# A change to a kernel

A Trainium2 kernel in raw Bass. Each change is traced through the code before it is run; then its result is given, and at the end why.

## The inputs

From the reference program:

~~~python
kernel_name = 'mk_xattn_ffn_d2_seqx_r4_1f1418'
~~~

The reference program's inputs, by name, type and shape:

~~~text
x: float32 [8, 256, 512]
ctx_2048: float32 [8, 256, 512]
mask_BxS2_ff1: float32 [8, 256]
L0_xattn_Wq: float32 [512, 512]
L0_xattn_bq: float32 [512]
L0_xattn_Wk: float32 [512, 512]
L0_xattn_bk: float32 [512]
L0_xattn_Wv: float32 [512, 512]
L0_xattn_bv: float32 [512]
L0_xattn_Wqf: float32 [64, 32]
L0_xattn_Wkf: float32 [64, 32]
L0_xattn_Wo: float32 [512, 512]
L0_xattn_bo: float32 [512]
L0_ffn_w_gate: float32 [1664, 512]
L0_ffn_w_up: float32 [1664, 512]
L0_ffn_w_down: float32 [512, 1664]
L1_xattn_wq: float32 [512, 2048]
L1_xattn_wk: float32 [512, 512]
L1_xattn_wv: float32 [512, 512]
L1_xattn_wo: float32 [2048, 512]
L1_xattn_wk_ctx: float32 [512, 512]
L1_xattn_wv_ctx: float32 [512, 512]
L1_xattn_q_norm_w: float32 [128]
L1_xattn_k_norm_w: float32 [128]
L1_ffn_gate_w: float32 [2048, 512]
L1_ffn_gate_b: float32 [2048]
L1_ffn_val_w: float32 [2048, 512]
L1_ffn_val_b: float32 [2048]
L1_ffn_out_w: float32 [512, 2048]
L1_ffn_out_b: float32 [512]
~~~

## The kernel

This version passes the check below. Parts that the changes do not touch are left out, as marked.

~~~python
# ... lines 1 to 4 stand in the diff
F32R = mybir.dt.float32r
BF16 = mybir.dt.bfloat16
ALU = mybir.AluOpType
ACT = mybir.ActivationFunctionType
AX = mybir.AxisListType
P = 128
B, S, D = 8, 256, 512
TB = S // P
NT = B * TB
KC = D // P
H0, HD0, FD = 16, 32, 64
PAIRS = H0 // 2
HW = HD0 + 1
# ... lines 18 to 23 stand in the diff
def f32(ap):
    return ap.bitcast(F32)
def flat(t3):
    return t3[:, :, :].rearrange("p a b -> p (a b)")
# ... lines 28 to 35 left out
class Tensors:
    def __init__(self, nc, ctx, phase):
        self.nc, self.ctx, self.phase, self.semaphores = nc, ctx, phase, []
    def sb(self, name, shape, dt=F32):
        return self.ctx.enter_context(self.nc.sbuf_tensor(f"{self.phase}_{name}", shape, dt))
    def pair(self, name, shape):
        return self.sb(name + "_hi", shape, F32R), self.sb(name + "_lo", shape, F32R)
    def ps(self, name, shape, dt=F32):
        return self.ctx.enter_context(self.nc.psum_tensor(f"{self.phase}_{name}", shape, dt))
    def sem(self, name):
        self.semaphores.append(self.nc.alloc_semaphore(f"{self.phase}_{name}"))
        return self.semaphores[-1]
    def sems(self, prefix, names):
        return {n: self.sem(f"{prefix}_{n}") for n in names.split()}
def end_phase(nc, t):
    nc.clear_and_free_semaphores(t.semaphores)
# ... lines 52 to 58 stand in the diff
    NST = 4
    stage = t.sb("stage", [P, NST, 2 * D])
# ... lines 61 to 67 left out
    x_ln = t.sb("x_ln", [P, TB, D])
    x_res = t.sb("x_res", [P, TB, D])
# ... lines 70 to 74 left out
    xn = t.sb("xn", [P, TB, D])
# ... lines 76 to 83 left out
    rden = t.sb("rden", [P, TB, H0])
# ... lines 85 to 90 stand in the diff
    loaded = t.sems("loaded", "const feat x ctx res mask " + " ".join(f"stage{i}" for i in range(NST)))
    init_done, half_ready, feat_zero = t.sem("init_done"), t.sem("half_ready"), t.sem("feat_zero")
    split_hi, split_lo = t.sem("split_hi"), t.sem("split_lo")
    ln_stats, ln_mom, ln_var, ln_rstd, xn_ready = (t.sem(n) for n in ("ln_stats", "ln_mom", "ln_var", "ln_rstd", "xn_ready"))
    den_done, rden_done, res_ready, stored = (t.sem(n) for n in ("den_done", "rden_done", "res_ready", "stored"))
    weights = [(d["WkT"], wk), (d["WqT"], wq), (d["WvT"], wv), (d["WoT"], wo)]
    NCH = 2 * len(weights)
    ready = {"k": 2, "q": 4, "v": 6, "o": 8}
    x_b = d["x"].rearrange("(b t p) n -> b p t n", p=P, t=TB)
    xw_b = d["xw"].rearrange("(b t p) n -> b p t n", p=P, t=TB)
# ... lines 101 to 108 stand in the diff
        return k < B, k > 0, k + 1 < B
    with nc.Block() as block:
        @block.sync
        def _(sp):
            sp.dma_start(x_ln[:, :, :], x_b[0]).then_inc(loaded["x"], 16)
            sp.dma_start(ctx_raw[:, :, :], d["ctxT"][0]).then_inc(loaded["ctx"], 16)
            for c in range(NCH):
# ... lines 116 to 127 left out
                src = weights[c // 2][0][:, (c % 2) * 2 * D:(c % 2 + 1) * 2 * D]
# ... lines 129 to 134 stand in the diff
                    sp.wait_ge(done["ctx"], b + 1)
                    sp.dma_start(ctx_raw[:, :, :], d["ctxT"][b + 1]).then_inc(loaded["ctx"], 16)
                    sp.wait_ge(done["kf"], 2 * (b + 1))
                    sp.dma_start(mask_b[:, :], d["mask"][b + 1]).then_inc(loaded["mask"], 16)
                if back:
                    sp.wait_ge(done["y"], b)
                    sp.dma_start(xw_b[b - 1], y[:, :, :]).then_inc(stored, 16)
# ... lines 142 to 147 stand in the diff
            def transposes(ps, rows):
# ... lines 149 to 186 left out
            def turn(b, k):
                front, back, _ = parts(k)
                if front:
# ... lines 190 to 195 stand in the diff
                        pe.wait_ge(done["qfb"], b)
# ... lines 197 to 243 left out
        def _(act):
# ... lines 245 to 256 left out
            def turn(b, k):
                front, back, prep = parts(k)
                if back:
# ... lines 260 to 262 left out
                    for h in range(2):
                        src = per_bank(area[2])[64 * h:64 * h + 64].rearrange("p k (r c) -> p k r c", r=4)
# ... lines 265 to 268 left out
                if front:
# ... lines 270 to 278 left out
                        act.wait_ge(full["kf1"], b)
# ... lines 280 to 285 stand in the diff
                    act.wait_ge(full["qT"], b + 1)
# ... lines 287 to 291 left out
                if back:
                    act.wait_ge(full["oT"], b)
# ... lines 294 to 299 stand in the diff
                    act.wait_ge(full["qfa"], b + 1)
# ... lines 301 to 305 left out
            run(act, turn)
# ... lines 307 to 312 stand in the diff
            def rstd_of(b):
                pool.wait_ge(ln_mom, b + 1)
                pool.tensor_tensor(var[:, :], moments[:, :, 1], eps[:, :], ALU.add).then_inc(ln_var, 1)
# ... lines 316 to 329 left out
            def turn(b, k):
                front, _, prep = parts(k)
                if prep:
                    rstd_of(b + 1)
                    ctx_lo(b + 1)
                if front:
                    res_bias(b)
            run(pool, turn)
        @block.vector
        def _(dve):
# ... lines 340 to 368 left out
            def lo_part(step, dst, ps, n):
                dve.wait_ge(hi[step], n)
# ... lines 371 to 376 stand in the diff
                        for c in range(ready["k"], NCH):
                            weight_lo(c)
                if back:
                    for tt in range(TB):
                        heads = per_bank(area[2 + tt]).rearrange("p k (h c) -> p k h c", c=HW)
                        dve.wait_ge(full[f"o{tt}"], b)
                        if tt == 0 and k > 1:
                            dve.wait_ge(full["oT"], b - 1)
                        dve.tensor_scalar(den[:, tt, :].rearrange("p (k h) -> p k h", k=2), heads[:, :, :, HD0], 1e-8, None, ALU.add).then_inc(den_done, 1)
                        dve.wait_ge(den_done, 2 * b + tt - 1)
                        dve.reciprocal(rden[:, tt, :], den[:, tt, :]).then_inc(rden_done, 1)
                        dve.wait_ge(rden_done, 2 * b + tt - 1)
                        dve.tensor_tensor(o_rows[:, tt, :].rearrange("p (k h e) -> p k h e", k=2, e=HD0), heads[:, :, :, 0:HD0],
                                          rden[:, tt, :].rearrange("p (k h) -> p k h", k=2).unsqueeze(3).broadcast_to([P, 2, 8, HD0]),
# ... lines 391 to 396 stand in the diff
                    dve.wait_ge(loaded["mask"], 16 * (b + 1))
                    if back:
                        dve.wait_ge(full["kv"], b)
                    for tt, a in ((0, 3), (1, 1)):
                        dve.wait_ge(full[f"kf{tt}"], b + 1)
# ... lines 402 to 407 stand in the diff
                    if k > 1:
# ... lines 409 to 414 stand in the diff
                        ins = dve.tensor_tensor(v[:, tt, :, 0:HD0], area[0][:, tt * D:tt * D + D].rearrange("p (h e) -> p h e", e=HD0),
                                                bv[:, :].rearrange("p (h e) -> p h e", e=HD0), ALU.add)
# ... lines 417 to 440 stand in the diff
    half, eps, magic = (consts[:, i:i + 1] for i in range(3))
    carrier = t.sb("carrier", [P, 1])
    if biased:
        gate_b, up_b, down_b = t.sb("gate_b", [P, width]), t.sb("up_b", [P, width]), t.sb("down_b", [P, D])
    x_ln, x_res, xn, xq_f = (t.sb(n, [P, D]) for n in ("x_ln", "x_res", "xn", "xq_f"))
    xq = t.sb("xq", [P, D], BF16)
    xqT = t.sb("xqT", [P, KC, P], BF16)
# ... lines 448 to 450 left out
    gate, h = t.sb("gate", [P, width]), t.sb("h", [P, width])
    up = t.sb("up", [P, width]) if biased else None
    h_max, h_top, h_step, h_inv, h_dq = t.sb("h_max", [P, 2]), *(t.sb(n, [P, 1]) for n in ("h_top", "h_step", "h_inv", "h_dq"))
    hq = t.sb("hq", [P, width], BF16)
    hqT = t.sb("hqT", [P, HC, P], BF16)
    y = t.sb("y", [P, D])
    if not biased:
        y_stats, y_moments, y_var, y_rstd = t.sb("y_stats", [P, 6]), t.sb("y_moments", [P, 2]), t.sb("y_var", [P, 1]), t.sb("y_rstd", [P, 1])
# ... lines 459 to 477 stand in the diff
        with eng.Fori(3, NT - 2) as n:
            tile(n, 3)
        for n in range(NT - 2, NT + (1 if biased else 2)):
            tile(n, n)
    def parts(k):
        return k < NT, 1 <= k <= NT, not biased and k >= 2, k + 1 < NT, k + 2 < NT
# ... lines 484 to 500 stand in the diff
                    sp.wait_ge(ln["xn"], n + 2)
                    sp.dma_start(x_ln[:, :], x_t[n + 2]).then_inc(loaded["x"], 16)
                if late:
                    sp.wait_ge(done["ynT"], n - 1)
                    sp.dma_start(d["xnT"][n - 2], ynT[:, :, :]).then_inc(storedT, 16)
                if mid:
                    sp.wait_ge(done["y"], n)
                    sp.dma_start(out_t[n - 1], y[:, :]).then_inc(stored, 16)
                if front:
                    sp.dma_start(x_res[:, :], x_t[n]).then_inc(loaded["res"], 16)
            run(sp, tile)
            sp.wait_ge(stored, 16 * NT)
            if not biased:
# ... lines 514 to 526 stand in the diff
                for c in range(KC):
                    mm = pe.transpose(area[2][:, :].bitcast(BF16)[:, c * P:c * P + P], xq[:, c * P:c * P + P], ident_b[:, :])
                mm.then_inc(full["xqT"], 1)
            x_T(0)
            def tile(n, k):
# ... lines 532 to 539 stand in the diff
                        for w, a, name in ((w_gate, 0, "gate"), (w_up, 1, "up")):
                            if a == 1 and half_no == 0 and k > 0:
                                pe.wait_ge(done["up"], 2 * n)
                                if k > 1:
# ... lines 544 to 549 stand in the diff
                                    mm = pe.matmul(area[2 * half_no + a][:, q * 512:q * 512 + Q4], xqT[:, c, :],
# ... lines 551 to 564 left out
                if late:
                    pe.wait_ge(lny["yn"], n - 1)
                    if front:
                        pe.wait_ge(done["up"], 2 * n + 2)
                    else:
                        pe.wait_ge(done["ynT"], n - 2)
                    for c in range(KC):
                        mm = pe.transpose(area[3][:, c * P:c * P + P], yn[:, c * P:c * P + P], ident[:, :])
# ... lines 573 to 579 stand in the diff
                    else:
# ... lines 581 to 587 left out
        def halves(ps):
            return ps[:, :].rearrange("p (k c) -> p k c", k=2)[:, :, 0:Q4]
        def hid(tensor, half_no):
# ... lines 591 to 604 stand in the diff
                act.wait_ge(ln["inv"], n + 1)
                if k > 0:
                    act.wait_ge(ln["xq"], n)
                act.activation(xq_f[:, :], xn[:, :], ACT.Identity, bias=magic, scale=x_inv[:, :]).then_inc(ln["xq_f"], 1)
            def evict_xT(n):
                act.wait_ge(full["xqT"], n + 1)
# ... lines 611 to 614 left out
            def tile(n, k):
                front, mid, late, next_x, prep = parts(k)
# ... lines 617 to 642 left out
                if front:
                    act.wait_ge(hs["inv"], n + 1)
                    for half_no in range(2):
                        act.activation(hid(h, half_no), hid(h, half_no), ACT.Identity, bias=magic, scale=h_inv[:, :]).then_inc(hs["hq_f"], 1)
# ... lines 647 to 649 left out
        @block.gpsimd
# ... lines 651 to 658 stand in the diff
                pool.wait_ge(chain["var"], n)
                pool.tensor_tensor(r[:, :], v[:, :], half, ALU.pow).then_inc(chain["rstd"], 1)
            def round_x(n, k):
                pool.wait_ge(ln["xq_f"], n + 1)
                if k > 0:
                    pool.wait_ge(full["xqT"], n)
# ... lines 665 to 670 left out
            def tile(n, k):
                front, mid, late, _, prep = parts(k)
# ... lines 673 to 681 left out
                if front:
                    for half_no in range(2):
# ... lines 684 to 686 left out
                        pool.tensor_tensor(hid(hq, half_no), hid(h, half_no), magic.unsqueeze(2).broadcast_to([P, 2, Q4]),
                                           ALU.subtract).then_inc(hs["hq"], 1)
                if prep:
                    round_x(n + 2, 2)
                if mid and not biased:
                    rstd_of(lny, y_moments, y_var, y_rstd, n)
# ... lines 693 to 715 stand in the diff
                dve.memset(carrier[:, :], 0.0)
                dve.bn_aggr(mom[:, :], st[:, :]).then_inc(chain["mom"], 1)
            def normalise(chain, dst, src, mom, r, n):
                dve.wait_ge(chain["rstd"], n)
                dve.tensor_scalar(dst[:, :], src[:, :], mom[:, 0:1], r[:, :], ALU.subtract, ALU.mult)\
                   .then_inc(chain["xn" if chain is ln else "yn"], 1)
# ... lines 722 to 724 left out
            def x_scale(n, k):
# ... lines 726 to 729 left out
                dve.tensor_reduce(x_max[:, :], xn[:, :], AX.X, ALU.max, apply_absolute_value=True).then_inc(ln["max"], 1)
                dve.wait_ge(ln["max"], n + 1)
                if k > 0:
                    dve.wait_ge(ln["dq"], n)
                dve.tensor_scalar(x_step[:, :], x_max[:, :], Q_EPS, 1.0 / 127.0, ALU.max, ALU.mult).then_inc(ln["step"], 1)
                dve.wait_ge(ln["step"], n + 1)
# ... lines 736 to 742 stand in the diff
            x_moments(1)
# ... lines 744 to 749 stand in the diff
                dve.wait_ge(full["gate"], 2 * n + half_no + 1)
                dve.scalar_tensor_tensor(out=hid(gate, half_no), in0=halves(area[2 * half_no]), scalar=x_dq[:, 0:1],
                                         in1=hid(gate_b, half_no), op0=ALU.mult, op1=ALU.add).then_inc(done["gate"], 1)
                dve.wait_ge(full["up"], 2 * n + half_no + 1)
                dve.scalar_tensor_tensor(out=hid(up, half_no), in0=halves(area[2 * half_no + 1]), scalar=x_dq[:, 1:2],
                                         in1=hid(up_b, half_no), op0=ALU.mult, op1=ALU.add).then_inc(done["up"], 1)
# ... lines 756 to 766 left out
            def tile(n, k):
                front, mid, late, next_x, prep = parts(k)
# ... lines 769 to 811 left out
                if front:
                    dve.tensor_tensor(h_dq[:, :], h_step[:, :], w_scale[:, 2:3], ALU.mult).then_inc(hs["dq"], 1)
                if prep:
# ... lines 815 to 821 stand in the diff
    def keys_of(tt):
# ... lines 823 to 829 stand in the diff
    cos, sin = t.sb("cos", [P, TB, HD1]), t.sb("sin", [P, TB, HD1])
    q_cos, q_sin, k_cos, k_sin = (t.sb(n, [P, TB, HD1]) for n in ("q_cos", "q_sin", "k_cos", "k_sin"))
    consts = t.sb("consts", [P, 2 + 2 * HG])
# ... lines 833 to 845 left out
    v = t.pair("v", [P, KB, HD1])
    s_max, n_bias, p_sum, p_inv = (t.sb(n, [P, 4, 2]) for n in ("s_max", "n_bias", "p_sum", "p_inv"))
    probs = t.sb("probs", [P, 4, 2, KB * P])
# ... lines 849 to 855 stand in the diff
    lo_half, hi_half = slice(0, 512), slice(512, 1024)
    qT_ps = [pD[:, lo_half], pD[:, hi_half]]
# ... lines 858 to 861 left out
    wo_ps = [pA[:, hi_half], pC[:, hi_half]]
    full = t.sems("full", "q qT0 qT1 kv kv_ctx keysT s pT o wo")
    hi = t.sems("hi", "qT keysT v pT oT xn ctx w")
    done = t.sems("done", "q qT kv kv_ctx keysT s pT o wo xn ctx")
    w_lo = t.sem("w_lo")
    loaded = t.sems("loaded", "const xn ctx res wq wkv wo")
    init_done, tables, rope_w = t.sem("init_done"), t.sem("tables"), t.sem("rope_w")
    lk = t.sems("lk", "sqq ssq sseq scq qa qb sqk ssk ssek rk ka krot max bias psum pinv p ysum")
    stored = t.sem("stored")
    src_b = src.rearrange("(b t p) n -> b p t n", p=P, t=TB)
    dst_b = dst.rearrange("(b t p) n -> b p t n", p=P, t=TB)
# ... lines 873 to 888 left out
    with nc.Block() as block:
        @block.sync
        def _(sp):
# ... lines 892 to 898 left out
            for name, dst_c in (("qw", q_w), ("kw", k_w)):
                w = row_bcast(d[name], HD1)
                sp.dma_start(dst_c[:, 0, :], w).then_inc(loaded["const"], 16)
                sp.dma_start(dst_c[:, 1, 0:64], w[:, 64:128]).then_inc(loaded["const"], 16)
                sp.dma_start(dst_c[:, 1, 64:128], w[:, 0:64]).then_inc(loaded["const"], 16)
# ... lines 904 to 936 stand in the diff
            def query(tt, n, w_group):
                if tt == 0:
                    pe.wait_ge(done["xn"], n + 1)
                    pe.wait_ge(w_lo, w_group)
# ... lines 941 to 983 left out
            def turn(g, b, n, pos):
                first, last = pos == "first", pos == "last"
# ... lines 986 to 1025 left out
                values(1, n)
# ... lines 1027 to 1032 stand in the diff
        def _(act):
            act.wait_ge(loaded["const"], 16 * 10)
# ... lines 1035 to 1071 left out
            def exps(u, n, first):
# ... lines 1073 to 1076 left out
                for j in range(2):
                    h = 2 * (u % 2) + j
                    ins = act.activation(probs[:, u, j, 0:kb * P], s_area[u][:, j * 512:j * 512 + kb * P], ACT.Exp,
                                         bias=n_bias[:, u, j:j + 1], scale=q_scale[:, u // 2, h:h + 1],
                                         accum_out=p_sum[:, u, j:j + 1])
# ... lines 1082 to 1091 left out
            def turn(g, b, n, pos):
                first, last = pos == "first", pos == "last"
                for tt in range(TB):
                    act.wait_ge(full[f"qT{tt}"], n + 1)
                    act.copy(qT[0][:, :, tt * P:tt * P + P], qT_ps[tt].rearrange("p (h q) -> p h q", h=HG)).then_inc(hi["qT"], 1)
                kv_part("kv", 0, n, first)
                if not last:
                    xn_hi(n + 2)
                if pos == "end":
                    weights_hi("wq", g + 2)
                kv_part("kv_ctx", 1, n, first)
                if pos == "end":
                    weights_hi("wkv", g + 2)
                act.wait_ge(full["keysT"], n + 1)
                act.copy(flat(keysT[0]), keysT_ps).then_inc(hi["keysT"], 1)
                if pos == "start":
                    weights_hi("wo", g + 1)
# ... lines 1109 to 1114 stand in the diff
                    probsT_hi(u, n)
# ... lines 1116 to 1126 stand in the diff
            for i, (out, table, w) in enumerate(((q_cos, cos, q_w[:, 0, :]), (q_sin, sin, q_w[:, 1, :]),
# ... lines 1128 to 1157 left out
            def turn(g, b, n, pos):
                last = pos == "last"
                if pos != "first":
                    pool.wait_ge(done["s"], 4 * n)
                q_pow(2 * n + 1, 0)
                q_pow(2 * n + 2, 1)
                k_norm(0, n)
                if not last:
                    xn_lo(n + 2)
                k_norm(1, n)
                if not last:
                    q_row(2 * n + 3, 0)
                    ctx_lo(n + 2)
                    q_row(2 * n + 4, 1)
            turns(pool, turn)
        @block.vector
        def _(dve):
            def weight_lo(which, k):
                dve.wait_ge(hi["w"], k)
                pair_t, raw = {"wq": (wq, flat(raw_wq)), "wkv": (wkv, raw_wkv[:, 0, :, :].rearrange("p a b -> p (a b)")),
# ... lines 1178 to 1248 left out
            def oT_lo(tt, n):
                lo_of([oT[z][:, :, tt * P:tt * P + P] for z in range(2)], o_ps[tt].rearrange("p (h q) -> p h q", h=HG),
                      hi["oT"], 2 * n + tt + 1, done["o"])
            def residual(tt, n, first):
# ... lines 1253 to 1263 stand in the diff
                kv_part(0, "kv", n, first)
# ... lines 1265 to 1270 stand in the diff
                if not first:
                    residual(1, n - 1, False)
# ... lines 1273 to 1278 stand in the diff
                row_max(1, n)
                row_max(2, n)
                normalise(0, n)
                row_max(3, n)
                normalise(1, n)
                normalise(2, n)
                probsT_lo(0, n)
                normalise(3, n)
                probsT_lo(1, n)
                probsT_lo(2, n)
                probsT_lo(3, n)
                oT_lo(0, n)
# ... lines 1291 to 1314 stand in the diff
    f = np.float32
    L = {}
# ... lines 1317 to 1321 left out
    for n in "qk":
        L[f"b{n}"] = a[f"L0_xattn_b{n}"].reshape(KC, P).T
# ... lines 1324 to 1335 stand in the diff
    for name, k, v in (("wkv", "wk", "wv"), ("wkv_ctx", "wk_ctx", "wv_ctx")):
        L[name] = np.stack([tiled(np.concatenate([x, y], 1), KC)
                            for x, y in zip(groups(a[f"L1_xattn_{k}"], HD1), groups(a[f"L1_xattn_{v}"], HD1))])
    L["wo"] = np.stack([tiled(w, HG) for w in a["L1_xattn_wo"].reshape(G1, HG * HD1, D)])
# ... lines 1340 to 1349 left out
    for name, arr in L.items():
        arr = np.ascontiguousarray(arr)
# ... lines 1352 to 1357 stand in the diff
    r = run(nc, [arrays], core_ids=[0])
    return r.results[0]["out_0"].reshape(B, S, D)
~~~

## The check

Each version is built for the chip and then run in the instruction-level simulator with its race detector on. The run must end, and the outputs must be finite and agree with the reference within bounds. A version can fail by a data race, a semaphore race, a deadlock, NaN or inf, wrong values, a read of memory that it has not written, or a refusal by the build. The simulator fills memory that was never written with NaN and refuses most reads of bytes that still belong to an earlier tile.

## Change 1, to the kernel above

~~~diff
--- before.py
+++ after.py
@@ -1,4 +1,5 @@
 from contextlib import ExitStack
+import numpy as np
 import concourse.bass as bass
 from concourse import mybir
 F32 = mybir.dt.float32
@@ -18,6 +19,7 @@
 H1, G1, HD1 = 16, 4, 128
 HG = H1 // G1
 I0, I1 = 1664, 2048
+TWC0, TWC1 = B // 2, B
 LN_EPS, RMS_EPS, Q_EPS = 1e-5, 1e-6, 1e-5
 MAGIC = 1.5 * 2.0 ** 23
 NEG = -1.0e30
@@ -52,7 +54,62 @@
     nc.all_engine_barrier()
 def row_bcast(vec, n):
     return vec.rearrange("(a n) -> a n", a=1).broadcast_to([P, n])
-def linear_attention_phase(nc, d, stack):
+class TernaryWeights:
+    def __init__(self, t, raw_dram, out_dram, w_scale):
+        self.raw_dram, self.out_dram, self.w_scale = raw_dram, out_dram, w_scale
+        self.chunks, self.width = raw_dram.shape[0], raw_dram.shape[3]
+        self.raw = t.sb("tw_raw", [P, 3, self.width])
+        self.out = t.sb("tw_out", [P, 3, self.width], BF16)
+        self.below = t.sb("tw_below", [P, self.width], BF16)
+        self.part, self.total = t.sb("tw_part", [P, 3]), t.sb("tw_total", [P, 3])
+        self.thr = t.sb("tw_thr", [P, 2, 3])
+        self.ones = t.sb("tw_ones", [P, P])
+        self.loaded, self.abs_done, self.summed, self.full, self.scaled, self.below_done, self.ternary, self.stored, self.ones_set = (
+            t.sem("tw_" + n) for n in "loaded abs_done summed full scaled below_done ternary stored ones_set".split())
+    def load(self, sp, c):
+        sp.dma_start(self.raw[:, :, :], self.raw_dram[c]).then_inc(self.loaded, 16)
+    def store(self, sp, c):
+        sp.dma_start(self.out_dram[c], self.out[:, :, :]).then_inc(self.stored, 16)
+    def abs_sum(self, act, c, j, first):
+        if j == 0:
+            act.wait_ge(self.loaded, 16 * (c + 1))
+            if not first:
+                act.wait_ge(self.summed, c)
+        if j or not first:
+            act.wait_ge(self.abs_done, 3 * c + j)
+        act.activation(self.below[:, :], self.raw[:, j, :], ACT.Abs, accum_out=self.part[:, j:j + 1]).then_inc(self.abs_done, 1)
+    def add_up(self, dve, c, first):
+        dve.wait_ge(self.abs_done, 3 * (c + 1))
+        if first:
+            dve.tensor_copy(self.total[:, :], self.part[:, :]).then_inc(self.summed, 1)
+        else:
+            dve.wait_ge(self.summed, c)
+            dve.tensor_tensor(self.total[:, :], self.total[:, :], self.part[:, :], ALU.add).then_inc(self.summed, 1)
+    def sum_partitions(self, pe, ps):
+        pe.wait_ge(self.ones_set, 1)
+        pe.wait_ge(self.summed, self.chunks)
+        pe.matmul(ps[:, 0:3], self.ones[:, :], self.total[:, :], start=True, stop=True).then_inc(self.full, 1)
+        pe.wait_ge(self.scaled, 1)
+    def thresholds(self, dve, ps):
+        dve.wait_ge(self.full, 1)
+        dve.tensor_scalar(self.w_scale[:, :], ps[:, 0:3], 1.0 / (P * self.chunks * self.width), Q_EPS, ALU.mult, ALU.max).then_inc(self.scaled, 1)
+        dve.wait_ge(self.scaled, 1)
+        for i, sign in enumerate((0.5, -0.5)):
+            dve.tensor_scalar(self.thr[:, i, :], self.w_scale[:, :], sign, None, ALU.mult).then_inc(self.scaled, 1)
+    def ternarise(self, dve, c, j, first):
+        if j == 0:
+            dve.wait_ge(self.loaded, 16 * (self.chunks + c + 1))
+            if first:
+                dve.wait_ge(self.scaled, 3)
+            else:
+                dve.wait_ge(self.stored, 16 * c)
+        if j or not first:
+            dve.wait_ge(self.ternary, 3 * c + j)
+        dve.tensor_scalar(self.below[:, :], self.raw[:, j, :], self.thr[:, 1, j:j + 1], None, ALU.is_lt).then_inc(self.below_done, 1)
+        dve.wait_ge(self.below_done, 3 * c + j + 1)
+        dve.scalar_tensor_tensor(out=self.out[:, j, :], in0=self.raw[:, j, :], scalar=self.thr[:, 0, j:j + 1], in1=self.below[:, :],
+                                 op0=ALU.is_gt, op1=ALU.subtract).then_inc(self.ternary, 1)
+def linear_attention_phase(nc, d, stack, w_scale):
     t = Tensors(nc, stack, "a")
     wq, wk, wv, wo = (t.pair(n, [P, KC, D]) for n in ("wq", "wk", "wv", "wo"))
     feat = t.sb("feat", [P, 2, 4 * FD])
@@ -85,6 +142,8 @@
     o_rows = t.sb("o_rows", [P, TB, D])
     y = t.sb("y", [P, TB, D])
     area = [t.ps(f"ps{i}", [P, 1024]) for i in range(4)]
+    tw = TernaryWeights(t, d["b_w"], d["b_ternary"], w_scale)
+    TWC = tw.chunks
     full = t.sems("full", "xnT kT o0 o1 qT oT kf0 kf1 y v qfa qfb kv")
     hi = t.sems("hi", "xnT oT ctx")
     done = t.sems("done", "xnT kT o qT oT kf y v qfa qfb kv ctx")
@@ -101,8 +160,11 @@
     def run(eng, turn):
         turn(0, 0)
         turn(1, 1)
-        with eng.Fori(2, B - 1) as b:
+        with eng.Fori(2, TWC) as b:
             turn(b, 2)
+        turn(TWC, TWC)
+        with eng.Fori(TWC + 1, B - 1) as b:
+            turn(b, TWC + 1)
         turn(B - 1, B - 1)
         turn(B, B)
     def parts(k):
@@ -129,6 +191,17 @@
                 sp.dma_start(stage[:, c % NST, :], src).then_inc(loaded[f"stage{c % NST}"], 16)
             def turn(b, k):
                 front, back, prep = parts(k)
+                if k < TWC:
+                    if k > 0:
+                        sp.wait_ge(tw.abs_done, 3 * b)
+                    tw.load(sp, b)
+                elif front:
+                    if k == TWC:
+                        sp.wait_ge(tw.abs_done, 3 * TWC)
+                    else:
+                        sp.wait_ge(tw.ternary, 3 * (b - TWC))
+                        tw.store(sp, b - TWC - 1)
+                    tw.load(sp, b - TWC)
                 if prep:
                     sp.wait_ge(xn_ready, b + 1)
                     sp.dma_start(x_ln[:, :, :], x_b[b + 1]).then_inc(loaded["x"], 16)
@@ -142,6 +215,9 @@
                 if front:
                     sp.dma_start(x_res[:, :, :], x_b[b]).then_inc(loaded["res"], 16)
             run(sp, turn)
+            sp.wait_ge(tw.ternary, 3 * TWC)
+            tw.store(sp, TWC - 1)
+            sp.wait_ge(tw.stored, 16 * TWC)
             sp.wait_ge(stored, 16 * B)
         @block.tensor
         def _(pe):
@@ -190,6 +266,8 @@
                     pe.wait_ge(xn_ready, b + 1)
                     if back:
                         pe.wait_ge(done["v"], b)
+                    if k == TWC:
+                        tw.sum_partitions(pe, area[0])
                     transposes(area[0], xn).then_inc(full["xnT"], 1)
                     pe.wait_ge(done["ctx"], b + 1)
                     if back:
@@ -280,6 +358,8 @@
                     for c in range(KC):
                         ins = act.activation(kT[:, c, :], area[1][:, c * S:c * S + S], ACT.Identity, bias=bqk[:, 1, c:c + 1])
                     ins.then_inc(done["kT"], 1)
+                    if k < TWC:
+                        tw.abs_sum(act, b, 0, k == 0)
                     if not back:
                         for c in range(ready["q"], NCH):
                             weight_hi(c)
@@ -294,6 +374,9 @@
                     if k > 1:
                         act.wait_ge(full["y"], b - 1)
                     act.copy(flat(oT[0]), area[2][:, :]).then_inc(hi["oT"], 1)
+                if k < TWC:
+                    tw.abs_sum(act, b, 1, k == 0)
+                    tw.abs_sum(act, b, 2, k == 0)
                 if prep:
                     ctx_hi(b + 1, False)
                 if front:
@@ -307,6 +390,7 @@
         @block.gpsimd
         def _(pool):
             pool.memset(feat[:, :, :], 0.0).then_inc(feat_zero, 1)
+            pool.memset(tw.ones[:, :], 1.0).then_inc(tw.ones_set, 1)
             pool.memset(half[:, :], -0.5)
             pool.memset(eps[:, :], LN_EPS).then_inc(half_ready, 1)
             pool.memset(kv[:, :, :], 0.0).then_inc(init_done, 1)
@@ -371,6 +455,8 @@
                 dve.tensor_tensor(dst[1], ps, f32(dst[0]), ALU.subtract).then_inc(done[step], 1)
             def turn(b, k):
                 front, back, prep = parts(k)
+                if k == TWC:
+                    tw.thresholds(dve, area[0])
                 if front:
                     lo_part("xnT", [xnT[z][:, :, :] for z in range(2)], area[0][:, :].rearrange("p (c s) -> p c s", c=KC), b + 1)
                     if not back:
@@ -391,6 +477,8 @@
                                           ALU.mult).then_inc(done["o"], 1)
                 if prep:
                     layernorm(b + 1)
+                if TWC <= k < B:
+                    tw.ternarise(dve, b - TWC, 0, k == TWC)
                 if back:
                     lo_part("oT", [oT[z][:, :, :] for z in range(2)], area[2][:, :].rearrange("p (c s) -> p c s", c=KC), b)
                 if front:
@@ -402,6 +490,8 @@
                         dve.tensor_scalar(kf[:, tt, :], area[a][:, :], 0.0, mask_b[:, tt:tt + 1], ALU.max, ALU.mult).then_inc(done["kf"], 1)
                 if prep:
                     normalise(b + 1, False)
+                if TWC <= k < B:
+                    tw.ternarise(dve, b - TWC, 1, k == TWC)
                 if back:
                     dve.wait_ge(full["y"], b)
                     dve.wait_ge(res_ready, b)
@@ -409,6 +499,10 @@
                         dve.wait_ge(stored, 16 * (b - 1))
                     dve.tensor_tensor(y[:, :, :], area[2][:, :].rearrange("p (t n) -> p t n", t=TB), x_res[:, :, :],
                                       ALU.add).then_inc(done["y"], 1)
+                if TWC <= k < B:
+                    tw.ternarise(dve, b - TWC, 2, k == TWC)
+                if k < TWC:
+                    tw.add_up(dve, b, k == 0)
                 if front:
                     dve.wait_ge(full["v"], b + 1)
                     for tt in range(TB):
@@ -417,24 +511,13 @@
                     ins.then_inc(done["v"], 1)
             run(dve, turn)
     end_phase(nc, t)
-def ffn_phase(nc, d, stack, phase, width, biased, src, dst):
+def ffn_phase(nc, d, stack, phase, width, biased, src, dst, w_scale):
     t = Tensors(nc, stack, phase)
     HC = width // P
     Q4 = width // 4
     H2 = width // 2
-    WSZ = KC * width
-    NCH, CH = 4, WSZ // 4
-    raw = [t.sb(f"raw{i}", [P, WSZ]) for i in range(2)]
-    junk = t.sb("junk", [P, CH])
-    below = t.sb("below", [P, CH], BF16)
     w_gate, w_up = t.sb("w_gate", [P, KC, width], BF16), t.sb("w_up", [P, KC, width], BF16)
     w_down = t.sb("w_down", [P, HC, D], BF16)
-    flat_w = [flat(w_gate), flat(w_up), flat(w_down)]
-    abs_sum = t.sb("abs_sum", [P, 3, NCH])
-    w_total = t.sb("w_total", [P, 3])
-    w_scale = t.sb("w_scale", [P, 3])
-    w_thr = t.sb("w_thr", [P, 2, 3])
-    ones = t.sb("ones", [P, P])
     ident = t.sb("ident", [P, P])
     ident_b = t.sb("ident_b", [P, P], BF16)
     consts = t.sb("consts", [P, 3])
@@ -459,19 +542,16 @@
         yn = t.sb("yn", [P, D])
         ynT = t.sb("ynT", [P, KC, P])
     area = [t.ps(f"ps{i}", [P, 1024]) for i in range(4)]
-    full = t.sems("full", "xqT ynT gate up hqT_lo hqT y stat")
+    full = t.sems("full", "xqT ynT gate up hqT_lo hqT y")
     done = t.sems("done", "xqT ynT gate up hqT_lo hqT_hi y")
-    loaded = t.sems("loaded", "const x res raw0 raw1")
-    abs_done, stat_read, scale_done, below_done, ternary = (t.sem(n) for n in ("abs_done", "stat_read", "scale_done", "below_done", "ternary"))
+    loaded = t.sems("loaded", "const bias x res gate up down")
     init_done, ident_ready = t.sem("init_done"), t.sem("ident_ready")
     ln = t.sems("ln", "stats mom var rstd xn max step inv dq xq_f xq")
     lny = t.sems("lny", "stats mom var rstd yn") if not biased else None
     hs = t.sems("h", "prod max top step inv dq hq_f hq silu y_part")
     stored, storedT = t.sem("stored"), t.sem("storedT")
-    raws = [d[f"{phase}_gate"], d[f"{phase}_up"], d[f"{phase}_down"]]
     x_t = src.rearrange("(t p) n -> t p n", p=P)
     out_t = dst.rearrange("(t p) n -> t p n", p=P)
-    NCONST = 4 if biased else 1
     def run(eng, tile):
         for n in range(3):
             tile(n, n)
@@ -484,17 +564,17 @@
     with nc.Block() as block:
         @block.sync
         def _(sp):
-            for j in range(2):
-                sp.dma_start(raw[j][:, :], raws[j]).then_inc(loaded[f"raw{j}"], 16)
+            sp.dma_start(x_ln[:, :], x_t[0]).then_inc(loaded["x"], 16)
             sp.dma_start(ident[:, :], d["ident"]).then_inc(loaded["const"], 16)
+            for j, (name, w) in enumerate((("gate", w_gate), ("up", w_up), ("down", w_down))):
+                sp.dma_start(flat(w).rearrange("p (c n) -> p c n", c=d[f"{phase}_ternary"].shape[0]),
+                             d[f"{phase}_ternary"][:, :, j, :].rearrange("c p n -> p c n")).then_inc(loaded[name], 16)
+                if j == 1:
+                    sp.wait_ge(ln["xn"], 1)
+                    sp.dma_start(x_ln[:, :], x_t[1]).then_inc(loaded["x"], 16)
             if biased:
                 for dst, src, n in ((gate_b, "gate_b", width), (up_b, "up_b", width), (down_b, "down_b", D)):
-                    sp.dma_start(dst[:, :], row_bcast(d[src], n)).then_inc(loaded["const"], 16)
-            sp.dma_start(x_ln[:, :], x_t[0]).then_inc(loaded["x"], 16)
-            sp.wait_ge(ternary, NCH)
-            sp.dma_start(raw[0][:, :], raws[2]).then_inc(loaded["raw0"], 16)
-            sp.wait_ge(ln["xn"], 1)
-            sp.dma_start(x_ln[:, :], x_t[1]).then_inc(loaded["x"], 16)
+                    sp.dma_start(dst[:, :], row_bcast(d[src], n)).then_inc(loaded["bias"], 16)
             def tile(n, k):
                 front, mid, late, _, prep = parts(k)
                 if prep:
@@ -514,13 +594,6 @@
                 sp.wait_ge(storedT, 16 * NT)
         @block.tensor
         def _(pe):
-            pe.wait_ge(init_done, 1)
-            for j in range(3):
-                pe.wait_ge(abs_done, NCH * (j + 1))
-                if j:
-                    pe.wait_ge(stat_read, j)
-                pe.matmul(area[0][:, 0:NCH], ones[:, :], abs_sum[:, j, :], start=True, stop=True).then_inc(full["stat"], 1)
-            pe.wait_ge(stat_read, 3)
             pe.wait_ge(ident_ready, 1)
             def x_T(n):
                 pe.wait_ge(ln["xq"], n + 1)
@@ -532,8 +605,6 @@
                 front, mid, late, next_x, _ = parts(k)
                 if front:
                     pe.wait_ge(done["xqT"], n + 1)
-                    if k == 0:
-                        pe.wait_ge(ternary, 2 * NCH)
                     if k > 1:
                         pe.wait_ge(done["hqT_hi"], n - 1)
                     for half_no in range(2):
@@ -544,6 +615,8 @@
                                     pe.wait_ge(done["y"], n - 1)
                             if a == 1 and half_no == 1 and late and k > 2:
                                 pe.wait_ge(done["ynT"], n - 2)
+                            if half_no == 0 and k == 0:
+                                pe.wait_ge(loaded[name], 16)
                             for q in range(2):
                                 col = half_no * H2 + q * Q4
                                 for c in range(KC):
@@ -573,7 +646,7 @@
                     mm.then_inc(full["ynT"], 1)
                 if mid:
                     if k == 1:
-                        pe.wait_ge(ternary, 3 * NCH)
+                        pe.wait_ge(loaded["down"], 16)
                     pe.wait_ge(done["hqT_lo"], n)
                     if front:
                         pe.wait_ge(done["up"], 2 * n + 1)
@@ -591,14 +664,7 @@
             return tensor[:, half_no * H2:half_no * H2 + H2].rearrange("p (k c) -> p k c", k=2)
         @block.scalar
         def _(act):
-            for j in range(3):
-                act.wait_ge(loaded[f"raw{j % 2}"], 16 * (j // 2 + 1))
-                for i in range(NCH):
-                    if i or j:
-                        act.wait_ge(abs_done, NCH * j + i)
-                    act.activation(junk[:, :], raw[j % 2][:, i * CH:i * CH + CH], ACT.Abs,
-                                   accum_out=abs_sum[:, j, i:i + 1]).then_inc(abs_done, 1)
-            act.wait_ge(loaded["const"], 16 * NCONST)
+            act.wait_ge(loaded["const"], 16)
             act.copy(ident_b[:, :], ident[:, :]).then_inc(ident_ready, 1)
             act.wait_ge(init_done, 1)
             def quantise_x(n, k):
@@ -651,8 +717,7 @@
         def _(pool):
             pool.memset(half, -0.5)
             pool.memset(eps, LN_EPS)
-            pool.memset(magic, MAGIC)
-            pool.memset(ones[:, :], 1.0).then_inc(init_done, 1)
+            pool.memset(magic, MAGIC).then_inc(init_done, 1)
             def rstd_of(chain, mom, v, r, n):
                 pool.wait_ge(chain["mom"], n)
                 pool.tensor_tensor(v[:, :], mom[:, 1:2], eps, ALU.add).then_inc(chain["var"], 1)
@@ -693,23 +758,6 @@
             run(pool, tile)
         @block.vector
         def _(dve):
-            for j in range(3):
-                dve.wait_ge(full["stat"], j + 1)
-                dve.tensor_reduce(w_total[:, j:j + 1], area[0][:, 0:NCH], AX.X, ALU.add).then_inc(stat_read, 1)
-                dve.wait_ge(stat_read, j + 1)
-                dve.tensor_scalar(w_scale[:, j:j + 1], w_total[:, j:j + 1], 1.0 / (P * WSZ), Q_EPS, ALU.mult, ALU.max).then_inc(scale_done, 1)
-                dve.wait_ge(scale_done, 3 * j + 1)
-                for i, sign in enumerate((0.5, -0.5)):
-                    dve.tensor_scalar(w_thr[:, i, j:j + 1], w_scale[:, j:j + 1], sign, None, ALU.mult).then_inc(scale_done, 1)
-                dve.wait_ge(scale_done, 3 * j + 3)
-                for i in range(NCH):
-                    src = raw[j % 2][:, i * CH:i * CH + CH]
-                    if i or j:
-                        dve.wait_ge(ternary, NCH * j + i)
-                    dve.tensor_scalar(below[:, :], src, w_thr[:, 1, j:j + 1], None, ALU.is_lt).then_inc(below_done, 1)
-                    dve.wait_ge(below_done, NCH * j + i + 1)
-                    dve.scalar_tensor_tensor(out=flat_w[j][:, i * CH:i * CH + CH], in0=src, scalar=w_thr[:, 0, j:j + 1], in1=below[:, :],
-                                             op0=ALU.is_gt, op1=ALU.subtract).then_inc(ternary, 1)
             def moments_of(chain, st, mom, src, n):
                 dve.bn_stats(st[:, :], src[:, :]).then_inc(chain["stats"], 1)
                 dve.wait_ge(chain["stats"], n)
@@ -736,7 +784,6 @@
                 dve.reciprocal(x_inv[:, :], x_step[:, :]).then_inc(ln["inv"], 1)
             def dequant_x(n):
                 dve.tensor_tensor(x_dq[:, :], x_step[:, :].broadcast_to([P, 2]), w_scale[:, 0:2], ALU.mult).then_inc(ln["dq"], 1)
-            dve.wait_ge(scale_done, 9)
             x_moments(0)
             x_scale(0, 0)
             dequant_x(0)
@@ -744,6 +791,8 @@
             x_scale(1, 1)
             def gate_up_biased(n, half_no, k):
                 if half_no == 0:
+                    if k == 0:
+                        dve.wait_ge(loaded["bias"], 16 * 3)
                     dve.wait_ge(ln["dq"], n + 1)
                     if k > 0:
                         dve.wait_ge(hs["prod"], 2 * n)
@@ -815,7 +864,7 @@
                     x_scale(n + 2, 2)
             run(dve, tile)
     end_phase(nc, t)
-def softmax_attention_phase(nc, d, stack, src, dst):
+def softmax_attention_phase(nc, d, stack, src, dst, w_scale):
     t = Tensors(nc, stack, "c")
     KB = 2 * TB
     LAST = G1 * B - 1
@@ -823,7 +872,8 @@
         return TB + tt + 1
     wq, wkv, wkv_ctx = t.pair("wq", [P, KC, HG * HD1]), t.pair("wkv", [P, KC, 2 * HD1]), t.pair("wkv_ctx", [P, KC, 2 * HD1])
     wo = t.pair("wo", [P, HG, D])
-    raw_wq, raw_wkv, raw_wo = t.sb("raw_wq", [P, KC, HG * HD1]), t.sb("raw_wkv", [P, 2, KC, 2 * HD1]), t.sb("raw_wo", [P, HG, D])
+    raw_wq, raw_wkv = t.sb("raw_wq", [P, KC, HG * HD1]), t.sb("raw_wkv", [P, 2, KC, 2 * HD1])
+    raw_wo = raw_wq
     raw_xn, raw_ctx = t.sb("raw_xn", [P, KC, TB, P]), t.sb("raw_ctx", [P, KC, S])
     xnT, ctxT = t.pair("xnT", [P, KC, S]), t.pair("ctxT", [P, KC, S])
     q_w, k_w = t.sb("q_w", [P, 2, HD1]), t.sb("k_w", [P, 2, HD1])
@@ -849,7 +899,7 @@
     probsT = [t.pair(f"probsT{tt}", [P, keys_of(tt), HG, P]) for tt in range(TB)]
     oT = t.pair("oT", [P, HG, S])
     x_res = t.sb("x_res", [P, TB, D])
-    y = t.sb("y", [P, TB, D])
+    tw = TernaryWeights(t, d["d_w"], d["d_ternary"], w_scale)
     pA, pB, pC, pD = (t.ps(n, [P, 1024]) for n in "ABCD")
     s_area = [pA, pB, pC, pD]
     t_area = [pB, pC, pD, pB]
@@ -904,33 +954,47 @@
             sp.dma_start(raw_ctx[:, :, :], d["ctxT"][0]).then_inc(loaded["ctx"], 16)
             for i, name in enumerate(("wkv", "wkv_ctx")):
                 sp.dma_start(raw_wkv[:, i, :, :], d[name][0].rearrange("p (k n) -> p k n", k=KC)).then_inc(loaded["wkv"], 16)
+            sp.wait_ge(w_lo, 1)
             sp.dma_start(raw_wo[:, :, :], d["wo"][0].rearrange("p (k n) -> p k n", k=HG)).then_inc(loaded["wo"], 16)
             def turn(g, b, n, pos):
+                first_group, last_group = isinstance(g, int) and g == 0, isinstance(g, int) and g == G1 - 1
+                if first_group:
+                    if pos != "first":
+                        sp.wait_ge(tw.abs_done, 3 * n)
+                    tw.load(sp, b)
+                elif last_group:
+                    if pos == "start":
+                        sp.wait_ge(tw.abs_done, 3 * B)
+                    else:
+                        sp.wait_ge(tw.ternary, 3 * b)
+                        tw.store(sp, b - 1)
+                    tw.load(sp, b)
                 nxt = 0 if pos in ("end",) else b + 1
                 if pos != "last":
                     sp.wait_ge(done["xn"], n + 1)
                     load_xn(nxt)
                     sp.wait_ge(done["ctx"], n + 1)
                     sp.dma_start(raw_ctx[:, :, :], d["ctxT"][nxt]).then_inc(loaded["ctx"], 16)
-                if pos in ("first", "start"):
-                    ng = G1 - 1 if isinstance(g, int) and g == G1 - 1 else g + 1
-                    if not (isinstance(g, int) and g == G1 - 1):
-                        sp.wait_ge(w_lo, 4 * g + 3)
-                        sp.dma_start(raw_wq[:, :, :], d["wq"][ng].rearrange("p (k n) -> p k n", k=KC)).then_inc(loaded["wq"], 16)
-                        for i, name in enumerate(("wkv", "wkv_ctx")):
-                            sp.dma_start(raw_wkv[:, i, :, :], d[name][ng].rearrange("p (k n) -> p k n", k=KC)).then_inc(loaded["wkv"], 16)
                 if pos != "first":
                     sp.wait_ge(done["wo"], 2 * n)
-                    sp.dma_start(dst_b[(b - 1) if pos not in ("start",) else B - 1], y[:, :, :]).then_inc(stored, 16)
+                    sp.dma_start(dst_b[(b - 1) if pos not in ("start",) else B - 1], x_res[:, :, :]).then_inc(stored, 16)
                     sp.wait_ge(stored, 16 * n)
                 res = src_b if isinstance(g, int) and g == 0 else dst_b
                 sp.dma_start(x_res[:, :, :], res[b]).then_inc(loaded["res"], 16)
-                if pos in ("first", "start") and not (isinstance(g, int) and g == G1 - 1):
+                if pos in ("first", "start") and not last_group:
                     sp.wait_ge(w_lo, 4 * g + 4)
+                    sp.dma_start(raw_wq[:, :, :], d["wq"][g + 1].rearrange("p (k n) -> p k n", k=KC)).then_inc(loaded["wq"], 16)
+                    for i, name in enumerate(("wkv", "wkv_ctx")):
+                        sp.dma_start(raw_wkv[:, i, :, :], d[name][g + 1].rearrange("p (k n) -> p k n", k=KC)).then_inc(loaded["wkv"], 16)
+                if pos == "end":
+                    sp.wait_ge(w_lo, 4 * g + 5)
                     sp.dma_start(raw_wo[:, :, :], d["wo"][g + 1].rearrange("p (k n) -> p k n", k=HG)).then_inc(loaded["wo"], 16)
             turns(sp, turn)
             sp.wait_ge(done["wo"], 2 * (LAST + 1))
-            sp.dma_start(dst_b[B - 1], y[:, :, :]).then_inc(stored, 16)
+            sp.dma_start(dst_b[B - 1], x_res[:, :, :]).then_inc(stored, 16)
+            sp.wait_ge(tw.ternary, 3 * B)
+            tw.store(sp, B - 1)
+            sp.wait_ge(tw.stored, 16 * B)
             sp.wait_ge(stored, 16 * (LAST + 1))
         @block.tensor
         def _(pe):
@@ -1027,6 +1091,8 @@
                 if pos in ("first", "start"):
                     pe.wait_ge(w_lo, 4 * g + 4)
                 project(0, n)
+                if pos == "end" and isinstance(g, int):
+                    tw.sum_partitions(pe, pD)
             turns(pe, turn)
             project(1, LAST)
         @block.scalar
@@ -1109,6 +1175,8 @@
                 if not last:
                     square_q(2 * n + 3, 0)
                     ctx_hi(n + 2)
+                if isinstance(g, int) and g == 0:
+                    tw.abs_sum(act, b, 0, first)
                 for u in range(4):
                     exps(u, n, first)
                 for u in range(4):
@@ -1116,11 +1184,16 @@
                 oT_hi(0, n)
                 if not last:
                     square_q(2 * n + 4, 1)
+                if isinstance(g, int) and g == 0:
+                    tw.abs_sum(act, b, 1, first)
                 oT_hi(1, n)
+                if isinstance(g, int) and g == 0:
+                    tw.abs_sum(act, b, 2, first)
             turns(act, turn)
         @block.gpsimd
         def _(pool):
             pool.memset(half, -0.5)
+            pool.memset(tw.ones[:, :], 1.0).then_inc(tw.ones_set, 1)
             pool.memset(q_eps, RMS_EPS)
             pool.memset(k_eps, HD1 * RMS_EPS).then_inc(init_done, 1)
             pool.wait_ge(loaded["const"], 16 * 10)
@@ -1253,11 +1326,10 @@
                 dve.wait_ge(full["wo"], 2 * n + tt + 1)
                 if tt == 0:
                     dve.wait_ge(loaded["res"], 16 * (n + 1))
-                    if not first:
-                        dve.wait_ge(stored, 16 * n)
-                dve.tensor_tensor(y[:, tt, :], wo_ps[tt], x_res[:, tt, :], ALU.add).then_inc(done["wo"], 1)
+                dve.tensor_tensor(x_res[:, tt, :], wo_ps[tt], x_res[:, tt, :], ALU.add).then_inc(done["wo"], 1)
             def turn(g, b, n, pos):
                 first, last = pos == "first", pos == "last"
+                first_group, last_group = isinstance(g, int) and g == 0, isinstance(g, int) and g == G1 - 1
                 for tt in range(TB):
                     lo_of([qT[z][:, :, tt * P:tt * P + P] for z in range(2)], qT_ps[tt].rearrange("p (h q) -> p h q", h=HG),
                           hi["qT"], 2 * n + tt + 1, done["qT"])
@@ -1265,6 +1337,8 @@
                 if pos == "end":
                     weight_lo("wq", 4 * g + 5)
                 kv_part(1, "kv_ctx", n, first)
+                if last_group:
+                    tw.ternarise(dve, b, 0, pos == "start")
                 if pos == "end":
                     weight_lo("wkv", 4 * g + 6)
                     weight_lo("wkv_ctx", 4 * g + 7)
@@ -1273,6 +1347,8 @@
                 lo_of([flat(keysT[z]) for z in range(2)], keysT_ps, hi["keysT"], n + 1, done["keysT"])
                 if pos == "start":
                     weight_lo("wo", 4 * g + 4)
+                if last_group:
+                    tw.ternarise(dve, b, 1, pos == "start")
                 if not last:
                     q_row(2 * n + 3, 0)
                 row_max(0, n)
@@ -1291,24 +1367,33 @@
                 if not last:
                     q_row(2 * n + 4, 1)
                 oT_lo(1, n)
+                if last_group:
+                    tw.ternarise(dve, b, 2, pos == "start")
                 residual(0, n, first)
+                if first_group:
+                    tw.add_up(dve, b, first)
+                    if pos == "end":
+                        tw.thresholds(dve, pD)
             turns(dve, turn)
             residual(1, LAST, False)
     end_phase(nc, t)
 def build(nc, d):
-    with ExitStack() as stack:
-        linear_attention_phase(nc, d, stack)
-    with ExitStack() as stack:
-        ffn_phase(nc, d, stack, "b", I0, False, d["xw"], d["xw"])
-    with ExitStack() as stack:
-        softmax_attention_phase(nc, d, stack, d["xw"], d["xw"])
-    with ExitStack() as stack:
-        ffn_phase(nc, d, stack, "d", I1, True, d["xw"], d["out"])
+    with ExitStack() as whole:
+        w_scale = [whole.enter_context(nc.sbuf_tensor(f"w_scale{i}", [P, 3], F32)) for i in range(2)]
+        with ExitStack() as stack:
+            linear_attention_phase(nc, d, stack, w_scale[0])
+        with ExitStack() as stack:
+            ffn_phase(nc, d, stack, "b", I0, False, d["xw"], d["xw"], w_scale[0])
+        with ExitStack() as stack:
+            softmax_attention_phase(nc, d, stack, d["xw"], d["xw"], w_scale[1])
+        with ExitStack() as stack:
+            ffn_phase(nc, d, stack, "d", I1, True, d["xw"], d["out"], w_scale[1])
 def tiled(a, chunks):
     n = a.shape[1]
     return a.reshape(chunks, P, n).transpose(1, 0, 2).reshape(P, chunks * n)
+def chunked(mats, chunks):
+    return np.stack([m.reshape(P, chunks, -1).transpose(1, 0, 2) for m in mats], axis=2)
 def kernel(**inputs):
-    import numpy as np
     import concourse.bacc as bacc
     from concourse.bass_utils import run_bass_kernel_spmd as run
     a = {k: np.asarray(v) for k, v in inputs.items()}
@@ -1324,12 +1409,8 @@
         L[f"W{n}fT"] = a[f"L0_xattn_W{n}f"].T
     for n in "vo":
         L[f"b{n}"] = a[f"L0_xattn_b{n}"]
-    L["b_gate"] = tiled(a["L0_ffn_w_gate"].T, KC)
-    L["b_up"] = tiled(a["L0_ffn_w_up"].T, KC)
-    L["b_down"] = tiled(a["L0_ffn_w_down"].T, I0 // P)
-    L["d_gate"] = tiled(a["L1_ffn_gate_w"].T, KC)
-    L["d_up"] = tiled(a["L1_ffn_val_w"].T, KC)
-    L["d_down"] = tiled(a["L1_ffn_out_w"].T, I1 // P)
+    L["b_w"] = chunked([tiled(a["L0_ffn_w_gate"].T, KC), tiled(a["L0_ffn_w_up"].T, KC), tiled(a["L0_ffn_w_down"].T, I0 // P)], TWC0)
+    L["d_w"] = chunked([tiled(a["L1_ffn_gate_w"].T, KC), tiled(a["L1_ffn_val_w"].T, KC), tiled(a["L1_ffn_out_w"].T, I1 // P)], TWC1)
     L["gate_b"], L["up_b"], L["down_b"] = a["L1_ffn_gate_b"], a["L1_ffn_val_b"], a["L1_ffn_out_b"]
     groups = lambda w, n: [w[:, g * n:(g + 1) * n] for g in range(G1)]
     L["wq"] = np.stack([tiled(w, KC) for w in groups(a["L1_xattn_wq"], HG * HD1)])
@@ -1352,6 +1433,8 @@
         arrays[f"in_{name}"] = arr
         d[name] = nc.dram_tensor(f"in_{name}", arr.shape, mybir.dt.from_np(arr.dtype), kind="ExternalInput").ap()
     d["out"] = nc.dram_tensor("out_0", (B * S, D), F32, kind="ExternalOutput").ap()
+    for phase in "bd":
+        d[f"{phase}_ternary"] = nc.dram_tensor(f"{phase}_ternary", L[f"{phase}_w"].shape, BF16, kind="Internal").ap()
     d["xw"] = nc.dram_tensor("xw", (B * S, D), F32, kind="Internal").ap()
     d["xnT"] = nc.dram_tensor("xnT", (NT, P, KC, P), F32, kind="Internal").ap()
     build(nc, d)
~~~

### Trace

1. Hunks in order.
- numpy becomes a module import; `TWC0, TWC1 = 4, 8`.
- New class `TernaryWeights`: SBUF raw, out, below, part, total, thr, ones, and nine semaphores.
- Phase a: `tw` is added; `run` is split at `TWC`; sp gains loads and stores; PE uses `area[0]` for a sum; act gets `abs_sum`, pool a memset of ones, DVE `add_up`/`thresholds`/`ternarise`.
- ffn: the statistics and ternary prologue is removed; weights arrive by DMA from `{phase}_ternary`; new semaphores bias, gate, up, down; `ones` goes and `init_done` moves to `magic`.
- Phase c: `raw_wo = raw_wq`; `y` is dropped and the residual is done in `x_res`; sp waits are reordered; `tw` runs in groups 0 and 3, summing in `pD`.
- `build`: two persistent `w_scale` tensors. Host: `chunked`, and Internal DRAM for the ternary weights.

2. Shapes. Phase b has 4·1664 = 6656 columns per matrix, and down has 13·512 = 6656. With 4 chunks, `chunked` gives [4,128,3,1664]. Phase d gives 8192/8 = 1024, so [8,128,3,1024]. `load` fills [P,3,width] from `raw_dram[c]`. The mean divides by P·4·1664, equal to the old P·WSZ. The ffn load views the flat weight as [P,c,n] and the source as "p c n" at fixed j, the inverse of `chunked`. These agree.

3. Phase a trips. `turn(0,0)`, `turn(1,1)`, Fori b=2,3; `turn(4,4)`; Fori b=5,6 with k=5; 7; 8. Every batch occurs once. For k=4 or 5, `front, back, prep` are all true, as for the old k=2.

4. sp and raw, first pass. Load 0; b=1 waits `abs_done` 3; b=3 waits 9; b=4 waits 12, then reloads chunk 0 (`loaded` reaches 80). b=5 waits `ternary` 3, stores 0, loads 1; b=7 waits 9, stores 2, loads 3; the tail waits 12, stores 3 and waits `stored` 64. `abs_sum` waits 16(c+1), `ternarise` 16(4+c+1): 80 for c=0, 128 for c=3. Only one load is in flight at a time, because the reuse wait implies that the previous load was consumed. No shared-count hazard.

5. part, total, below. `part` is rewritten for chunk c after `summed` c, so its last reader is complete. `below` is rewritten after `abs_done` 3c+j. `total` waits on its own count. `ternarise` at c=0 waits `scaled` 3, which follows `summed` 4 and `abs_done` 12, so act's writes to `below` are over. `out` is rewritten after `stored` 16c. Ordered.

6. Can act at k=0 deadlock? `abs_sum(b, 0)` waits for a load that sp issues after eight stage loads over four slots. Chunk 7 needs chunk 3 split. On act the loop after the new call is `range(ready["q"], NCH)`, chunks 4 to 7, so splitting 0 to 3 belongs to earlier, omitted lines. DVE low parts 2 and 3 precede 4 in `range(ready["k"], NCH)` and need only their own high parts. No cycle appears.

7. PE sum at k=4. PE has waited `done["v"]` 4, so `area[0]` is free. It waits `summed` 4, made by DVE in turn 3 before v. It writes columns 0:3 and waits `scaled` 1. DVE begins turn 4 with `thresholds`, waiting `full` 1, reading PSUM, then raising `scaled`. Only then do the transposes overwrite the bank. PE's earlier `xn_ready` 5 comes from turn 3's normalise. No cycle, no bank conflict. `w_scale` is read for `thr` only after `scaled` 1.

8. Progress of sp, turn 5: it blocks on `ternary` 3, from DVE late in turn 4. That needs x_ln, mask, x_res and the y store that sp handled by turn 4. It closes.

9. ffn weight load. The stores ended before `tw.stored` was satisfied and then `end_phase` makes a barrier, so the DRAM read follows the write. PE waits `loaded[name]` 16 before the first gate and up, and `loaded["down"]` 16 at k=1. sp between up and down waits `ln["xn"]` 1, which needs only x tile 0, already issued. Bias: DVE waits 48 before `gate_b`; `down_b` comes later in the dataflow. `loaded["const"]` now counts one DMA and act waits 16. Total-only waits meet the DMA completion rule in the Trainium skill's DMA page.

10. Waits that left with the removed block. PE no longer needs `ones`. Act still waits `init_done` before `magic`. Pool reads `eps` and `half`, which it wrote itself; formerly DVE's statistics put `init_done` transitively in front of `mom`. Is there now a naked Pool RAW? Each Q7 core reads only the partitions it wrote itself, and the Trainium skill's GPSIMD page warns about partitions of a different core. The prologue lines that start the first `rstd_of` are omitted and may contain a wait, since the printed part shows none. An open risk, not a shown fault.

11. Phase c aliasing. `raw_wo` has the same [P,4,512] shape. Initial wo waits `w_lo` 1. At first/start sp waits 4g+4 (wo consumed) before wq of g+1; at end it waits 4g+5 (that wq consumed) before wo of g+1. DVE's printed numbers are wq 4g+5, wkv 4g+6 and 4g+7, wo 4g+4 in its group. Each low part follows its high part through `hi["w"]`, so both readers have finished. wo is needed in the next start turn, after sp's end turn. No cycle.

12. In-place residual. `residual(1, n-1)` brings `done["wo"]` to 2n; sp then stores `x_res`, waits `stored` 16n, and loads batch n. `residual(0, n)` waits `loaded["res"]` 16(n+1), which stands above it. The dropped `stored` wait guarded only y and is implied. Later groups read rows whose stores were waited for.

13. Ternary in phase c. Group 0: sp waits `abs_done` 3n; group 3: starts at 24, then `ternary` 3b. Counts match eight chunks. `add_up` for b=7 follows `residual(0, n)`, whose PE project precedes `sum_partitions`; act's last `abs_sum` follows `oT_hi(1, n)`, whose values also precede it. So `summed` reaches 8 with PE waiting. `thresholds` then releases PE. No cycle.

14. Is `pD` free at that point? Its scores and probsT were read before project. `qT_ps` also lives in pD, and `full["qT..."]` for the next batch is consumed at the next turn's start; whether its transposes come before `project` stands in omitted lines. Left open.

15. Space. Phase c gains tw (12288+6144+2048+512 and small tensors) and loses 12288, about +8.8 KB. Phase a gains about 34 KB and ffn shrinks. Totals cannot be formed, as allocations are omitted; dropping y and raw_wo compensates most of phase c.

16. Weighing: no printed line shows a fault. The riskiest access is `raw_wo` in `raw_wq`, closed by `sp.wait_ge(w_lo, 4 * g + 5)` and its 4g+4 partner. Residual risks, in order: the Pool constants, pD against the next qT, SBUF in phase c. The forecast is a pass.

Verdict before the run: it passes the check (chance of passing: 71 in 100).

### Result

The version passed the check.

## Why change 1 passed

A near version deadlocked:

~~~text
DeadlockException: Deadlock detected!
simulate(): machine quiescent with 20 timeline(s) still parked — deadlock:
  core 0 I-8295: parked on SemWait { wait: SyncWait { sync_type: semaphore, id: 127, ant_name: Some("d_ln_xn"), wait_mode: sem_ge_imm, wait_value: Some(1), wait_reg: None }, receive_overhead_ns: 0 }
  core 0 I-8354: parked on SemWait { wait: SyncWait { sync_type: semaphore, id: 133, ant_name: Some("d_ln_xq"), wait_mode: sem_ge_imm, wait_value: Some(1), wait_reg: None }, receive_overhead_ns: 29 }
[cut]
~~~

From that version to this one:

~~~diff
--- before.py
+++ after.py
@@ -785,6 +785,4 @@
             def dequant_x(n):
                 dve.tensor_tensor(x_dq[:, :], x_step[:, :].broadcast_to([P, 2]), w_scale[:, 0:2], ALU.mult).then_inc(ln["dq"], 1)
-            if biased:
-                dve.wait_ge(loaded["bias"], 16 * 3)
             x_moments(0)
             x_scale(0, 0)
@@ -794,4 +792,6 @@
             def gate_up_biased(n, half_no, k):
                 if half_no == 0:
+                    if k == 0:
+                        dve.wait_ge(loaded["bias"], 16 * 3)
                     dve.wait_ge(ln["dq"], n + 1)
                     if k > 0:
~~~

The weak point is the load order in the second feed-forward phase. The sync queue issues `x_t[0]`, `ident`, gate and up, then stops at `sp.wait_ge(ln["xn"], 1)`. Only after that come `x_t[1]`, down and the three bias DMAs that raise `loaded["bias"]` to 48. `ln["xn"]` is raised by VectorE when it normalises tile 0, so VectorE must reach that work without needing a bias.

The line that keeps it right is `dve.wait_ge(loaded["bias"], 16 * 3)` inside `gate_up_biased`, under `k == 0`. It stands after `x_moments(0)`, `x_scale(0, 0)` and `x_scale(1, 1)`, and still before `gate_b` is read.

The near version had the same wait ahead of `x_moments(0)`. VectorE then waited for biases that sync would issue only after `xn`, which VectorE had not made: a cycle. The message shows I-8295 parked on `d_ln_xn` at 1, likely that sync wait. I-8354, on `d_ln_xq` at 1, is likely TensorE at `x_T(0)`, held up behind it. VectorE's own wait is not in the uncut part.

The deciding rule comes from the code and the message: an engine stopped at a wait issues nothing behind it. The passing version was not run on a chip.

The trace in hindsight. The forecast was right. Step 9 decided it for the risky place: `xn` at 1 "needs only x tile 0, already issued", and VectorE waits 48 before `gate_b`. It did not say that this works only because the bias wait stands after the statistics, and step 16 called `raw_wo` in `raw_wq` the riskiest access instead.

Step 6 leaned on left-out weight splits, step 10 on the left-out first `rstd_of` calls, step 14 on the left-out transposes into `pD`, and step 15 on left-out allocations. The pass settles these for the build and the simulator only.

To carry over. When bulk loads are reordered around a wait on compute, list what the sync queue issues after that wait, and check that the engine which must satisfy it does not first wait for one of those loads.
